# Split-precision operands packed into idle contraction rows: attention scores and the half-height FFN tile

A Trainium2 kernel in raw Bass, reviewed for correctness before it was run.

## The reference

~~~python
import numpy as np
import jax
import jax.numpy as jnp
def _softmax(x, axis=-1):
    return jax.nn.softmax(x, axis=axis)
def _gelu(x):
    return jax.nn.gelu(x, approximate=True)
def _silu(x):
    return jax.nn.silu(x)
def _sigmoid(x):
    return jax.nn.sigmoid(x)
def _layernorm(x, axis=-1, eps=1e-05):
    m = jnp.mean(x, axis=axis, keepdims=True)
    v = jnp.var(x, axis=axis, keepdims=True)
    return (x - m) / jnp.sqrt(v + eps)
def _scatter_add(tgt, idx, src, axis=0):
    return tgt.at[idx].add(src)
def _segment_sum(src, seg, n):
    return jax.ops.segment_sum(src, seg, n)
kernel_name = 'mk_flamingo_gated_d1_seqx_r4_7792cc'
def setup_inputs(seed: int=0):
    np.random.seed(seed)
    _w = jnp.asarray
    def _rec_inputs():
        import jax
        import jax.numpy as jnp
        _rk = jax.random.key(seed)
        x = -0.0003929 + 0.9999 * jax.random.normal(jax.random.fold_in(_rk, 1), (16, 128, 1024), jnp.float32)
        _lenS = 128 - jax.random.randint(jax.random.fold_in(_rk, 7), (16,), 0, max(1, 128 // 4) + 1, jnp.int32)
        _lenS2 = 128 - jax.random.randint(jax.random.fold_in(_rk, 8), (16,), 0, max(1, 128 // 4) + 1, jnp.int32)
        _ctx_4096P = jax.random.normal(jax.random.fold_in(_rk, 11), (16, 16, 1024), jnp.float32)
        _ctx_4096c = jax.random.dirichlet(jax.random.fold_in(_rk, 511), 0.3 * jnp.ones((16,), jnp.float32), (16, 128))
        _ctx_4096t = jnp.einsum('bsk,bkd->bsd', _ctx_4096c, _ctx_4096P)
        _ctx_4096t = _ctx_4096t * jax.lax.rsqrt(jnp.mean(jnp.square(_ctx_4096t)) + 1e-12) * 0.953939
        ctx_4096 = 2.81802e-05 + 1.00001 * (_ctx_4096t + 0.3 * jax.random.normal(jax.random.fold_in(_rk, 611), (16, 128, 1024), jnp.float32))
        _g = jax.random.normal(jax.random.fold_in(_rk, 9001), (2, 1), jnp.float32)
        _g = jnp.sign(_g) * jnp.maximum(jnp.abs(_g), 1.0) + (_g == 0) * 1.0
        g_xattn = _g[0]
        g_ffn = _g[1]
        return (x, ctx_4096, g_xattn, g_ffn)
    x, ctx_4096, g_xattn, g_ffn = _rec_inputs()
    def _L0_xattn_setup():
        import jax, jax.numpy as jnp
        import numpy as np
        EMBED = 1024
        HEADS = 32
        GROUP = 4
        KV_HEADS = HEADS // GROUP
        HEAD_DIM = EMBED // HEADS
        B, S = (2, 512)
        key = jax.random.key(seed)
        ks = jax.random.split(key, 7)
        scale = 0.02
        return {'queries': jax.random.normal(ks[0], (B, S, EMBED), dtype=jnp.float32), 'keys': jax.random.normal(ks[1], (B, S, EMBED), dtype=jnp.float32), 'values': jax.random.normal(ks[2], (B, S, EMBED), dtype=jnp.float32), 'Wq': jax.random.normal(ks[3], (EMBED, EMBED), dtype=jnp.float32) * scale, 'Wk': jax.random.normal(ks[4], (EMBED, KV_HEADS * HEAD_DIM), dtype=jnp.float32) * scale, 'Wv': jax.random.normal(ks[5], (EMBED, KV_HEADS * HEAD_DIM), dtype=jnp.float32) * scale, 'Wo': jax.random.normal(ks[6], (EMBED, EMBED), dtype=jnp.float32) * scale}
    _L0_xattn_all = _L0_xattn_setup()
    _L0_xattn_in = {k: v for k, v in _L0_xattn_all.items() if k in ('Wq', 'Wk', 'Wv', 'Wo')}
    del _L0_xattn_all
    def _L0_ffn_setup():
        import jax, jax.numpy as jnp
        import numpy as np
        D = 1024
        F = 2752
        B, S = (4, 512)
        key = jax.random.key(seed)
        k_x, k_g, k_u, k_d = jax.random.split(key, 4)
        scale = 0.02
        return {'x': jax.random.normal(k_x, (B, S, D), dtype=jnp.float32), 'W_gate': jax.random.normal(k_g, (F, D), dtype=jnp.float32) * scale, 'W_up': jax.random.normal(k_u, (F, D), dtype=jnp.float32) * scale, 'W_down': jax.random.normal(k_d, (D, F), dtype=jnp.float32) * scale}
    _L0_ffn_all = _L0_ffn_setup()
    _L0_ffn_in = {k: v for k, v in _L0_ffn_all.items() if k in ('W_gate', 'W_up', 'W_down')}
    del _L0_ffn_all
    return {'x': x, 'ctx_4096': ctx_4096, 'g_xattn': g_xattn, 'g_ffn': g_ffn, 'L0_xattn_Wq': _L0_xattn_in['Wq'], 'L0_xattn_Wk': _L0_xattn_in['Wk'], 'L0_xattn_Wv': _L0_xattn_in['Wv'], 'L0_xattn_Wo': _L0_xattn_in['Wo'], 'L0_ffn_W_gate': _L0_ffn_in['W_gate'], 'L0_ffn_W_up': _L0_ffn_in['W_up'], 'L0_ffn_W_down': _L0_ffn_in['W_down']}
def reference(x, ctx_4096, g_xattn, g_ffn, L0_xattn_Wq, L0_xattn_Wk, L0_xattn_Wv, L0_xattn_Wo, L0_ffn_W_gate, L0_ffn_W_up, L0_ffn_W_down):
    import jax
    import jax.numpy as jnp
    def _L0_xattn_ref(queries, keys, values, Wq, Wk, Wv, Wo):
        import jax, jax.numpy as jnp
        import numpy as np
        EMBED = 1024
        HEADS = 32
        GROUP = 4
        KV_HEADS = HEADS // GROUP
        HEAD_DIM = EMBED // HEADS
        B, S = (2, 512)
        b, s, _ = queries.shape
        q = (queries @ Wq).reshape(b, s, KV_HEADS, GROUP, HEAD_DIM)
        k = (keys @ Wk).reshape(b, s, KV_HEADS, HEAD_DIM)
        v = (values @ Wv).reshape(b, s, KV_HEADS, HEAD_DIM)
        scale = 1.0 / jnp.sqrt(jnp.asarray(HEAD_DIM, dtype=q.dtype))
        scores = jnp.einsum('bqhgd,bkhd->bhgqk', q, k) * scale
        attn = jax.nn.softmax(scores, axis=-1)
        out = jnp.einsum('bhgqk,bkhd->bqhgd', attn, v)
        out = out.reshape(b, s, EMBED)
        return out @ Wo
    def _L0_ffn_ref(x, W_gate, W_up, W_down):
        import jax, jax.numpy as jnp
        import numpy as np
        D = 1024
        F = 2752
        B, S = (4, 512)
        out_shape = x.shape[:-1] + (W_down.shape[0],)
        xt = x.reshape(-1, x.shape[-1])
        up = xt @ W_up.T
        gate = jax.nn.silu(xt @ W_gate.T)
        y = gate * up @ W_down.T
        return y.reshape(out_shape)
    x = x + jnp.tanh(g_xattn[0]) * _L0_xattn_ref(_layernorm(x, axis=-1), ctx_4096, ctx_4096, L0_xattn_Wq, L0_xattn_Wk, L0_xattn_Wv, L0_xattn_Wo)
    x = x + jnp.tanh(g_ffn[0]) * _L0_ffn_ref(_layernorm(x, axis=-1), L0_ffn_W_gate, L0_ffn_W_up, L0_ffn_W_down)
    return x
_drawn_inputs = setup_inputs
def setup_inputs(seed=0):
    import zlib
    import numpy as np
    out = dict(_drawn_inputs(seed))
    spreads = {}
    factors = {}
    for name, (base, spread) in spreads.items():
        noise = np.random.default_rng([zlib.crc32(name.encode()), seed]).standard_normal(out[name].shape)
        drawn = base * np.exp(spread * noise) if base else spread * noise
        out[name] = jnp.asarray(drawn.astype(out[name].dtype))
    for name, factor in factors.items():
        out[name] = (out[name] * factor).astype(out[name].dtype)
    return out
~~~

## The kernel before

This version passed the check below.

Parts that the change does not touch are left out, as marked.

~~~python
from contextlib import ExitStack
import concourse.bass as bass
from concourse import mybir
P = 128
BATCH, SEQ, D = 16, 128, 1024
HEADS, KV_HEADS, HD = 32, 8, 32
GQ = HEADS // KV_HEADS
F = 2752
EPS = 1e-5
SCALE = float(HD) ** -0.5
TOK = 512
NB = TOK // SEQ
NG = BATCH // NB
K8 = D // P
HALF = 512
NH = D // HALF
NQ = D // P
NKV = 2 * KV_HEADS * HD // P
FT = -(-F // P)
FR = F % P
MIX = FT - 2
NC = NQ + NKV + 2 * FT - 1
WKV, WFF = NQ, NQ + NKV
CS = 4
NO = D // P
NR = NO + FT
RS = 4
UNITS = NB * NH * GQ
PAIRS = UNITS // 2
BLOCKS = 4
TR_BANKS = (1, 0, 2, 3)
CHUNKS = FT // 2
YN = NB * NH
LOOPS = 4
STEPS = UNITS + 5
COL_STEP = {4: 1, 5: 3, 6: 8, 7: 10, 8: 16, 9: 18, 10: 33, 11: 34}
ROW_STEP = {0: 5, 1: 14, 2: 19, 3: 22}
def q_bank(i):
    return 3 + i if i < 2 else 6 + i % 2
def gate_tile(f):
    return WFF + 2 * f - (1 if f > MIX else 0)
def extra_slot(i):
    if i < 2:
# ... lines 44 to 47 left out
ACT = mybir.ActivationFunctionType
ALU = mybir.AluOpType
AX_X = mybir.AxisListType.X
def gated_cross_attention_ffn(nc, x, ctx_t, wc, wr, g_xattn, g_ffn, out):
    with ExitStack() as ctx:
# ... lines 53 to 67 left out
        wc_raw, _ = sb("wc_raw", [P, 2, K8 * P])
        wr_h, _ = sb("wr_h", [P, RS, D], F32R)
        wr_l, _ = sb("wr_l", [P, RS, D], F32R)
        wr_raw, _ = sb("wr_raw", [P, D])
        kc_h, _ = sb("kc_h", [P, 2, TOK], F32R)
        kc_l, _ = sb("kc_l", [P, 2, TOK], F32R)
        vc_h, _ = sb("vc_h", [P, NB, 2 * P], F32R)
        vc_l, _ = sb("vc_l", [P, NB, 2 * P], F32R)
        qo_h, o_qh = sb("qo_h", [P, 2 * GQ, TOK], F32R)
        qo_l, o_ql = sb("qo_l", [P, 2 * GQ, TOK], F32R)
        h_h = at("h_h", [P, 4, TOK], F32R, o_qh)
        h_l = at("h_l", [P, 4, TOK], F32R, o_ql)
        wx_h = at("wx_h", [P, 2, K8, P], F32R, o_qh + 4 * TOK * 4)
        wx_l = at("wx_l", [P, 2, K8, P], F32R, o_ql + 4 * TOK * 4)
# ... lines 82 to 84 left out
        xn, o_kb = sb("xn", [P, NB, D])
        kb_h = at("kb_h", [P, NB, HALF], F32R, o_kb)
        kb_l = at("kb_l", [P, NB, HALF], F32R, o_kb + 8192)
        ct_h = at("ct_h", [P, 2, K8, P], F32R, o_kb)
        ct_l = at("ct_l", [P, 2, K8, P], F32R, o_kb + 8192)
# ... lines 90 to 94 left out
        sg = at("sg", [P, 2, HALF], F32, o_pb)
        hf = at("hf", [P, 2, HALF], F32, o_pb + 4096)
        wo_raw = at("wo_raw", [P, 2, D], F32, o_pb)
        kn, _ = sb("kn", [P, 2, 2 * P])
# ... lines 99 to 109 left out
        ps = ctx.enter_context(nc.psum_tensor("ps", [P, 8, HALF], F32))
        def sem(name):
            return ctx.enter_context(nc.semaphore(name))
# ... lines 113 to 180 left out
        def _(sp):
            def load_wc(g, i, last, src=None):
                sp.wait_ge(wc_lo, wcn(g, i, last) - (0 if i == 0 else 1))
                sp.dma_start(wc_raw[:, i % 2, :], wc[i] if src is None else src).then_inc(wc_in[i % 2], 16)
            def load_wr(g, i, src=None):
                if i > 0:
                    sp.wait_ge(wr_lo, g * NR + (i if i != 7 else 5))
                sp.dma_start(wr_raw[:, :], wr[i] if src is None else src).then_inc(wr_in, 16)
            def load_ct(G, b, src):
                if b >= 2:
                    sp.wait_ge(ct_lo, G * NB + (b - 1))
                sp.dma_start(ct_raw[:, b % 2, :], src).then_inc(ct_in[b % 2], 16)
            def body(g, last):
                for i in (4, 5):
# ... lines 195 to 212 left out
                src = x[g * NB:(g + 1) * NB] if last else x[bass.ds(g * NB, NB), :, :]
                sp.dma_start(x1[:, :, :], src.rearrange("t p n -> p t n")).then_inc(x1_in, 16)
                load_wr(g, 7)
                if not last:
# ... lines 217 to 221 left out
                if not last:
                    sp.wait_ge(kv_done, g * NB + 2 * NB)
                    src = x[bass.ds(g * NB + NB, NB), :, :]
                    sp.dma_start(xn[:, :, :], src.rearrange("t p n -> p t n")).then_inc(xn_in, 16)
                with sp.Fori(0, LOOPS) as i:
                    for c in range(4):
# ... lines 228 to 261 left out
            for i in (2, 3):
                load_wc(0, i, False)
            with sp.Fori(0, NG - 1) as g:
                body(g, False)
            body(NG - 1, True)
            sp.wait_ge(stored, 16 * NB * NG + 1)
        @block.gpsimd
        def _(pool):
# ... lines 270 to 281 left out
            def body(g, last):
                pool.wait_ge(xt1_done, g * 8 + 8)
                pool.wait_ge(kv_done, g * NB + NB)
                pool.sem_inc(passed, 1)
                for buf in (kb_h, kb_l, vp_h, vp_l):
                    ins = nc.gpsimd.memset(buf[:, :, :].bitcast(F32) if buf in (kb_h, kb_l)
                                           else buf[:, :, :, :].bitcast(F32), 0.0)
                ins.then_inc(kb_zero, 1)
                for n in range(UNITS):
                    pool.wait_ge(inverted, g * UNITS + (n + 1))
                    p = pb[:, n % 4, :].rearrange("p (j k) -> p j k", j=4)
                    r = bass.AP(rinv, (n % 4) * 4, [[16, P], [1, 4], [0, P]])
                    nc.gpsimd.tensor_tensor(p, p, r, ALU.mult).then_inc(normed, 1)
                for t in range(NB):
                    rsqrt(g, t, mv2, g * (2 * NB) + (NB + t + 1), rs2)
# ... lines 297 to 301 left out
            with pool.Fori(0, NG - 1) as g:
                body(g, False)
            body(NG - 1, True)
        @block.scalar
        def _(act):
            def copy(out, in_, scale=1.0):
                return nc.scalar.activation(out, in_, ACT.Copy, scale=scale)
            def split_wc(g, i, last, extra=0):
                act.wait_ge(wc_in[i % 2], wc_arrived(g, i, last) + extra)
                copy(column_slot(i)[0], wc_raw[:, i % 2, :].rearrange("p (k m) -> p k m", k=K8)).then_inc(wc_hi, 1)
            def split_wr(g, i, extra=0):
                if i in (5, 6):
                    act.wait_ge(wo_in[i - 5], g * 16 + 16)
                    copy(wr_h[:, i % RS, :], wo_raw[:, i - 5, :]).then_inc(wr_hi, 1)
                else:
                    act.wait_ge(wr_in, g * (16 * (NR - 2)) + 16 * (i + 1 if i < 5 else i - 1) + extra)
                    copy(wr_h[:, i % RS, :], wr_raw[:, :]).then_inc(wr_hi, 1)
            def split_ct(G, b):
                act.wait_ge(ct_in[b % 2], ct_arrived(G, b))
                if b >= 2:
                    act.wait_ge(kv_done, G * NB + (b - 1))
                copy(ct_h[:, b % 2, :, :], ct_raw[:, b % 2, :].rearrange("p (k m) -> p k m", k=K8)).then_inc(ct_hi, 1)
            def kv_out(G, b):
                act.wait_ge(kv_done, G * NB + (b + 1))
                if b >= 2:
                    act.wait_ge(kt_done, G * NB + (b - 1))
                copy(kn[:, b % 2, :], ps[:, b % 2, 0:2 * P]).then_inc(k_nat, 1)
                copy(vc_h[:, b, :], ps[:, b % 2, 2 * P:4 * P]).then_inc(v_hi, 1)
            def kt_out(G, b):
                act.wait_ge(kt_done, G * NB + (b + 1))
                copy(kc_h[:, :, b * P:(b + 1) * P],
                     ps[:, 2 + b % 2, 0:2 * P].rearrange("p (a m) -> p a m", a=2)).then_inc(k_hi, 1)
            def xt_out(G, t, h, done, hi, bank):
                act.wait_ge(done, G * 8 + (2 * t + h + 1))
                copy(xt_h[:, 4 * h:4 * h + 4, t * P:(t + 1) * P],
                     ps[:, bank, :].rearrange("p (k m) -> p k m", k=4)).then_inc(hi, 1)
            def q_out(g, i):
                act.wait_ge(wc_used, used(g, i))
                copy(qo_h[:, i, :], ps[:, q_bank(i), :], SCALE).then_inc(q_hi, 1)
            def pt_out(g, n):
                m, gi = n // 2, n % 2
                act.wait_ge(pt_done, g * UNITS + (n + 1))
                if m >= 2:
                    act.wait_ge(pv_done, g * PAIRS + (m - 1))
                copy(pt_h[:, m % 2, :, gi * P:(gi + 1) * P],
                     ps[:, 3 + n % 2, :].rearrange("p (j q) -> p j q", j=4)).then_inc(pt_hi, 1)
            def exps(g, n):
                act.wait_ge(maxed, g * UNITS + (n + 1))
                if n >= 4:
                    act.wait_ge(pt_done, g * UNITS + (n - 3))
                for j in range(4):
                    ins = nc.scalar.activation(pb[:, n % 4, j * P:(j + 1) * P], ps[:, n % 3, j * P:(j + 1) * P],
                                               ACT.Exp, bias=nmx[:, n % 4, j:j + 1],
                                               accum_out=sums[:, n % 4, j:j + 1])
                ins.then_inc(exped, 1)
            def o_out(g, m):
                k, b = m // NB, m % NB
                act.wait_ge(pv_done, g * PAIRS + (m + 1))
                copy(qo_h[:, 2 * k:2 * k + 2, b * P:(b + 1) * P],
                     ps[:, 5, 0:2 * P].rearrange("p (g q) -> p g q", g=2)).then_inc(o_hi, 1)
            def hidden(g, f, fi, before, after):
                s = f % 2
                rows = P if f != MIX else FR
                act.wait_ge(wc_used, used(g, gate_tile(f)) + fi * 8)
                act.wait_ge(up_free, g * FT + (f + (1 if f < MIX else 2)) + fi * 4)
                if f == MIX:
                    nc.scalar.activation(sg[0:FR, 0, :], ps[0:FR, 0, :], ACT.Silu)
                    copy(sg[0:FR, 1, :], ps[FR:P, 0, :]).then_inc(gate_free, 1)
                else:
                    nc.scalar.activation(sg[:, s, :], ps[:, 2 * s, :], ACT.Silu).then_inc(gate_free, 1)
                before()
                act.wait_ge(up_free, g * FT + (f + 3) + fi * 4)
                copy(h_h[0:rows, f % 4, :], hf[0:rows, s, :]).then_inc(h_hi, 1)
                after()
            def body(g, last):
# ... lines 377 to 400 left out
                G = g + 1
# ... lines 402 to 433 left out
                with act.Fori(0, LOOPS) as i:
                    for c in range(4):
# ... lines 436 to 440 left out
                        hidden(g, c, i, before, after)
                for f in range(4 * LOOPS, FT):
                    def before(f=f):
                        if f < MIX:
                            split_wr(g, 8 + f)
                            split_wc(g, 16 + 2 * f, last)
                        else:
                            if not last:
                                split_wc(G, f - MIX, False)
                            split_wr(g, 8 + f)
                    def after(f=f):
# ... lines 452 to 454 left out
                if not last:
                    for q in range(2 * NB):
                        xt_out(G, q // 2, q % 2, xt1_done, xt1_hi, TR_BANKS[q % 4])
                        if q in (3, 5):
                            split_wc(G, 2 + q // 5, False)
            split_ct(0, 0)
            for i in range(NKV):
                act.wait_ge(kv_in[i], 16)
                copy(wc_h[:, i, :, :], kv_raw[:, i, :].rearrange("p (k m) -> p k m", k=K8)).then_inc(wc_hi, 1)
            split_ct(0, 1)
            act.wait_ge(gates_in, 32)
            nc.scalar.activation(tg[:, :], gates[:, :], ACT.Tanh).then_inc(tg_ready, 1)
            act.wait_ge(tg_ready, 1)
            copy(tg[:, :], tg[:, :]).then_inc(gate_free, 2)
            def xt1(t):
                for h in range(2):
# ... lines 471 to 479 left out
            kt_out(0, 1)
            split_wc(0, 0, False)
            xt1(2)
            xt1(3)
            split_wc(0, 1, False)
            kv_out(0, 3)
            kt_out(0, 2)
            kt_out(0, 3)
            split_wc(0, 2, False)
            split_wc(0, 3, False)
            with act.Fori(0, NG - 1) as g:
                body(g, False)
            body(NG - 1, True)
        @block.vector
        def _(dve):
            def minus(out, whole, hi):
                return nc.vector.tensor_tensor(out, whole, hi.bitcast(F32), ALU.subtract)
            def split_wc(g, i, last, extra=0):
                dve.wait_ge(wc_hi, wcn(g, i, last) + 1 + extra)
                hi, lo = column_slot(i)
                minus(lo, wc_raw[:, i % 2, :].rearrange("p (k m) -> p k m", k=K8), hi).then_inc(wc_lo, 1)
            def split_wr(g, i, extra=0):
                dve.wait_ge(wr_hi, g * NR + (i + 1) + extra)
                raw = wo_raw[:, i - 5, :] if i in (5, 6) else wr_raw[:, :]
                minus(wr_l[:, i % RS, :], raw, wr_h[:, i % RS, :]).then_inc(wr_lo, 1)
            def split_ct(G, b):
                dve.wait_ge(ct_hi, G * NB + (b + 1))
                minus(ct_l[:, b % 2, :, :], ct_raw[:, b % 2, :].rearrange("p (k m) -> p k m", k=K8),
                      ct_h[:, b % 2, :, :]).then_inc(ct_lo, 1)
            def v_out(G, b):
                dve.wait_ge(v_hi, G * NB + (b + 1))
                minus(vc_l[:, b, :], ps[:, b % 2, 2 * P:4 * P], vc_h[:, b, :]).then_inc(v_lo, 1)
            def k_out(G, b):
                dve.wait_ge(k_hi, G * NB + (b + 1))
                minus(kc_l[:, :, b * P:(b + 1) * P], ps[:, 2 + b % 2, 0:2 * P].rearrange("p (a m) -> p a m", a=2),
                      kc_h[:, :, b * P:(b + 1) * P]).then_inc(k_lo, 1)
            def xt_out(G, t, h, hi, lo, bank):
                dve.wait_ge(hi, G * 8 + (2 * t + h + 1))
                where = (slice(None), slice(4 * h, 4 * h + 4), slice(t * P, (t + 1) * P))
                minus(xt_l[where], ps[:, bank, :].rearrange("p (k m) -> p k m", k=4), xt_h[where]).then_inc(lo, 1)
            def q_out(g, i):
                dve.wait_ge(q_hi, g * NQ + (i + 1))
                nc.vector.scalar_tensor_tensor(qo_l[:, i, :], ps[:, q_bank(i), :], SCALE, qo_h[:, i, :].bitcast(F32),
                                               ALU.mult, ALU.subtract).then_inc(q_lo, 1)
            def build_kb(g, a, b):
                for kb, kc in ((kb_h, kc_h), (kb_l, kc_l)):
                    for j in range(4):
                        rows = slice(j * HD, (j + 1) * HD)
                        ins = nc.vector.tensor_copy(kb[rows, b, j * P:(j + 1) * P],
                                                    kc[rows, a, b * P:(b + 1) * P].bitcast(F32))
                ins.then_inc(kb_built, 1)
            def build_vp(g, m):
                a, b = m // NB // 2, m % NB
                for vp, vc in ((vp_h, vc_h), (vp_l, vc_l)):
                    dst = bass.AP(vp, (m % 2) * 4 * P, [[8 * P, P], [P + HD, 4], [1, HD]])
                    ins = nc.vector.tensor_copy(dst, vc[:, b, a * P:(a + 1) * P].rearrange("p (j d) -> p j d", j=4).bitcast(F32))
                ins.then_inc(vp_built, 1)
            def row_max(g, n):
                dve.wait_ge(s_done, g * UNITS + (n + 1))
                nc.vector.tensor_reduce(nmx[:, n % 4, :], ps[:, n % 3, :].rearrange("p (j k) -> p j k", j=4),
                                        AX_X, ALU.max, negate=True).then_inc(maxed, 1)
            def invert(g, n):
                dve.wait_ge(exped, g * UNITS + (n + 1))
                nc.vector.reciprocal(rinv[:, n % 4, :], sums[:, n % 4, :]).then_inc(inverted, 1)
            def pt_out(g, n):
                m, gi = n // 2, n % 2
                dve.wait_ge(pt_hi, g * UNITS + (n + 1))
                where = (slice(None), m % 2, slice(None), slice(gi * P, (gi + 1) * P))
                minus(pt_l[where], ps[:, 3 + n % 2, :].rearrange("p (j q) -> p j q", j=4), pt_h[where]).then_inc(pt_lo, 1)
            def o_out(g, m):
                k, b = m // NB, m % NB
                dve.wait_ge(o_hi, g * PAIRS + (m + 1))
                where = (slice(None), slice(2 * k, 2 * k + 2), slice(b * P, (b + 1) * P))
                minus(qo_l[where], ps[:, 5, 0:2 * P].rearrange("p (g q) -> p g q", g=2), qo_h[where]).then_inc(o_lo, 1)
            def stats(G, t, src, counted, done):
                for h in range(2):
                    ins = nc.vector.bn_stats(st[:, t % 2, 6 * h:6 * h + 6], src[:, t, h * HALF:(h + 1) * HALF])
                ins.then_inc(counted, 1)
                dve.wait_ge(counted, G * NB + (t + 1))
                dve.sem_inc(passed, 1)
                nc.vector.bn_aggr(mv[:, t, :], st[:, t % 2, :]).then_inc(done, 1)
            def normalise(G, t, dst, src, rs, done):
                dve.wait_ge(rs, G * NB + (t + 1))
                nc.vector.tensor_scalar(dst, src, mv[:, t, 0:1], rstd[:, t:t + 1],
                                        ALU.subtract, ALU.mult).then_inc(done, 1)
            def hidden(g, f, fi, before, after):
                s = f % 2
                rows = P if f != MIX else FR
                dve.wait_ge(gate_free, g * FT + (f + 3) + fi * 4)
                if f == MIX:
                    nc.vector.tensor_tensor(hf[0:FR, s, :], sg[0:FR, 0, :], sg[0:FR, 1, :], ALU.mult).then_inc(up_free, 1)
                    before()
                else:
                    before()
                    dve.wait_ge(wc_used, used(g, gate_tile(f) + 1) + fi * 8)
                    nc.vector.tensor_tensor(hf[:, s, :], sg[:, s, :], ps[:, 2 * s + 1, :], ALU.mult).then_inc(up_free, 1)
                dve.wait_ge(h_hi, g * FT + (f + 1) + fi * 4)
                minus(h_l[0:rows, f % 4, :], hf[0:rows, s, :], h_h[0:rows, f % 4, :]).then_inc(h_lo, 1)
                after()
            def add_y(g, c, fi, ids=range(YN)):
                for idx in ids:
                    t, d = idx // NH, idx % NH
                    dve.wait_ge(y_done, g * (CHUNKS * YN) + (c * YN + idx + 1) + fi * (2 * YN))
                    place = x1[:, t, d * HALF:(d + 1) * HALF]
                    nc.vector.scalar_tensor_tensor(place, ps[:, 4 + idx % 4, :], tg[:, 1:2], place,
                                                   ALU.mult, ALU.add).then_inc(y_free, 1)
            def body(g, last):
                dve.wait_ge(kb_zero, g + 1)
                dve.wait_ge(k_lo, g * NB + NB)
                dve.wait_ge(v_lo, g * NB + NB)
                for b in range(NB):
                    build_kb(g, 0, b)
                build_vp(g, 0)
                build_vp(g, 1)
                for i in (0, 1):
                    q_out(g, i)
                for n in range(STEPS + 1):
                    k, r = n // 8, n % 8
                    if 1 <= n < UNITS + 1:
# ... lines 599 to 616 left out
                    if n >= 11 and n % 2 == 1 and n <= 17:
                        b = (n - 11) // 2
                        dve.wait_ge(s_done, g * UNITS + (8 + 2 * b + 2))
                        build_kb(g, 1, b)
                for e in range(4):
# ... lines 622 to 624 left out
                G = g + 1
                dve.wait_ge(x1_in, g * 16 + 16)
                for t in range(NB):
                    dve.wait_ge(o_done, g * NB + (t + 1))
                    for d in range(NH):
                        place = x1[:, t, d * HALF:(d + 1) * HALF]
                        nc.vector.scalar_tensor_tensor(place, ps[:, 2 * t + d, :], tg[:, 0:1], place,
                                                       ALU.mult, ALU.add).then_inc(x1_add, 1)
                    dve.wait_ge(x1_add, g * YN + (2 * t + 2))
                    stats(g, t, x1, st2, mv2)
# ... lines 635 to 704 left out
                else:
# ... lines 706 to 710 left out
                    add_y(g, 10, 0, (0, 1))
                    split_wc(G, 2, False)
                    xt1(2)
                    add_y(g, 10, 0, (2, 3))
                    xt1(3)
                    split_wc(G, 3, False)
                    add_y(g, 10, 0, (4, 5, 6, 7))
            nc.vector.memset(st[:, 0, :], 0.0).then_inc(up_free, 2)
            nc.vector.memset(st[:, 1, :], 0.0).then_inc(y_free, 4)
            dve.wait_ge(up_free, 2)
            dve.wait_ge(y_free, 4)
            split_ct(0, 0)
            for i in range(NKV):
                dve.wait_ge(wc_hi, i + 1)
                minus(wc_l[:, i, :, :], kv_raw[:, i, :].rearrange("p (k m) -> p k m", k=K8),
                      wc_h[:, i, :, :]).then_inc(wc_lo, 1)
            split_ct(0, 1)
# ... lines 728 to 745 left out
            k_out(0, 1)
            split_wc(0, 0, False)
            xt1(2)
            xt1(3)
            split_wc(0, 1, False)
            v_out(0, 3)
            k_out(0, 2)
            k_out(0, 3)
            split_wc(0, 2, False)
            split_wc(0, 3, False)
            with dve.Fori(0, NG - 1) as g:
                body(g, False)
            body(NG - 1, True)
        @block.tensor
        def _(pe):
            def three(out, w_h, w_l, m_h, m_l, first, last):
                pe.matmul(out, w_h, m_h, start=first, stop=False)
                pe.matmul(out, w_h, m_l, start=False, stop=False)
                return pe.matmul(out, w_l, m_h, start=False, stop=last)
            def column_tile(out, i, ks):
                hi, lo = column_slot(i)
                for k in ks:
                    ins = three(out, hi[:, k, :], lo[:, k, :], xt_h[:, k, :], xt_l[:, k, :],
                                k == 0, k == K8 - 1)
                return ins
            def q_tile(g, i, ks):
                if ks[0] == 0:
                    pe.wait_ge(wc_lo, wcn(g, i, False) + 1)
                    if i >= 4:
                        pe.wait_ge(q_lo, g * NQ + (i - 1))
                ins = column_tile(ps[:, q_bank(i), :], i, ks)
                if ks[-1] == K8 - 1:
                    ins.then_inc(wc_used, 1)
            def scores(g, n):
                k, b, gi = n // 8, n % 8 // 2, n % 2
                a, iq = k // 2, 2 * k + gi
                pe.wait_ge(q_lo, g * NQ + (iq + 1))
                pe.wait_ge(kb_built, g * (2 * NB) + (a * NB + b + 1))
                if n >= 3:
                    pe.wait_ge(exped, g * UNITS + (n - 2))
                toks = slice(b * P, (b + 1) * P)
                three(ps[:, n % 3, :], qo_h[:, iq, toks], qo_l[:, iq, toks], kb_h[:, b, :], kb_l[:, b, :],
                      True, True).then_inc(s_done, 1)
            def transpose_p(g, n):
                pe.wait_ge(normed, g * UNITS + (n + 1))
                if n >= 2:
                    pe.wait_ge(pt_lo, g * UNITS + (n - 1))
                for j in range(4):
                    ins = pe.transpose(ps[:, 3 + n % 2, j * P:(j + 1) * P], pb[:, n % 4, j * P:(j + 1) * P], ident[:, :])
                ins.then_inc(pt_done, 1)
            def weigh_values(g, m):
                pe.wait_ge(pt_lo, g * UNITS + (2 * m + 2))
                pe.wait_ge(vp_built, g * PAIRS + (m + 1))
                if m >= 1:
                    pe.wait_ge(o_lo, g * PAIRS + m)
                for j in range(4):
                    ins = three(ps[:, 5, 0:2 * P], vp_h[:, m % 2, j, :], vp_l[:, m % 2, j, :],
                                pt_h[:, m % 2, j, :], pt_l[:, m % 2, j, :], j == 0, j == 3)
                ins.then_inc(pv_done, 1)
            def o_part(e, t, d):
                toks, cols = slice(t * P, (t + 1) * P), slice(d * HALF, (d + 1) * HALF)
                return three(ps[:, 2 * t + d, :], qo_h[:, e, toks], qo_l[:, e, toks],
                             wr_h[:, e % RS, cols], wr_l[:, e % RS, cols], e == 0, e == NO - 1)
            def kv(G, b):
                pe.wait_ge(ct_lo, G * NB + (b + 1))
                if b >= 2:
                    pe.wait_ge(v_lo, G * NB + (b - 1))
                for k in range(K8):
                    ins = three(ps[:, b % 2, :].rearrange("p (s m) -> p s m", s=CS),
                                ct_h[:, b % 2, k, :], ct_l[:, b % 2, k, :], wc_h[:, :, k, :], wc_l[:, :, k, :],
                                k == 0, k == K8 - 1)
                ins.then_inc(kv_done, 1)
            def kt(G, b):
                pe.wait_ge(k_nat, G * NB + (b + 1))
                if b >= 2:
                    pe.wait_ge(k_lo, G * NB + (b - 1))
                for a in range(2):
                    ins = pe.transpose(ps[:, 2 + b % 2, a * P:(a + 1) * P], kn[:, b % 2, a * P:(a + 1) * P], ident[:, :])
                ins.then_inc(kt_done, 1)
            def xt(src, h, bank, done):
                for c in range(4):
                    k = 4 * h + c
                    ins = pe.transpose(ps[:, bank, c * P:(c + 1) * P], src[:, k * P:(k + 1) * P], ident[:, :])
                ins.then_inc(done, 1)
            def gate_up(g, f, fi, last):
                s = f % 2
                for u in range(2):
                    i = gate_tile(f) + u
                    pe.wait_ge(wc_lo, wcn(g, i, last) + 1 + fi * 8)
                    pe.wait_ge(up_free if u else gate_free, g * FT + (f + 1) + fi * 4)
                    if not last and f < 2 and f + u > 0:
                        pe.wait_ge(k_lo if f else v_lo, g * NB + (2 * NB - (1 if f and not u else 0)))
                    column_tile(ps[:, 2 * s + u, :], i, range(K8)).then_inc(wc_used, 1)
            def y_part(c, idx, us):
                t, d = idx // NH, idx % NH
                toks, cols = slice(t * P, (t + 1) * P), slice(d * HALF, (d + 1) * HALF)
                for u in us:
                    s, r = (2 * c + u) % 4, FR if 2 * c + u == MIX else P
                    ins = three(ps[:, 4 + idx % 4, :], h_h[0:r, s, toks], h_l[0:r, s, toks],
                                wr_h[0:r, s, cols], wr_l[0:r, s, cols], u == 0, u == 1)
                return ins
            def down(g, c, fi, ids=range(YN)):
                if ids[0] == 0:
                    pe.wait_ge(wr_lo, g * NR + (NO + 2 * c + 2) + fi * 4)
                    pe.wait_ge(h_lo, g * FT + (2 * c + 2) + fi * 4)
                for idx in ids:
                    pe.wait_ge(y_free, g * (CHUNKS * YN) + (c * YN + idx + 1) + fi * (2 * YN))
                    y_part(c, idx, (0, 1)).then_inc(y_done, 1)
            def body(g, last):
                pe.wait_ge(xt1_lo, g * 8 + 8)
                pe.wait_ge(k_lo, g * NB + NB)
                q_tile(g, 0, range(K8))
                pe.wait_ge(y_free, g * (CHUNKS * YN) + 4)
                q_tile(g, 1, range(K8))
                for n in range(STEPS):
                    k, r = n // 8, n % 8
                    if k < 3 and r < 7:
                        lo, hi = r * 16 // 7, (r + 1) * 16 // 7
                        for i in range(2):
                            ks = [w - 8 * i for w in range(lo, hi) if w // 8 == i]
                            if ks:
                                q_tile(g, 2 * k + 2 + i, ks)
# ... lines 868 to 871 left out
                    if k == 3:
                        if r == 0:
                            pe.wait_ge(o_lo, g * PAIRS + PAIRS // 2)
                            pe.wait_ge(q_lo, g * NQ + NQ)
                        if r % NH == 0:
                            pe.wait_ge(wr_lo, g * NR + (r // NH + 1))
# ... lines 878 to 889 left out
                for e in range(4):
                    for d in range(NH):
                        ins = o_part(e, 2, d)
                    ins.then_inc(o_first, 1)
                for t in range(NB):
                    for e in range(4, NO):
                        if t == 0:
                            pe.wait_ge(wr_lo, g * NR + (e + 1))
                        for d in range(NH):
                            ins = o_part(e, t, d)
                    ins.then_inc(o_done, 1)
                G = g + 1
                def xt2(t):
# ... lines 903 to 909 left out
                if not last:
                    pe.wait_ge(wc_lo, wcn(g, WKV + 3, False) + 1)
                    pe.wait_ge(x1_add, g * YN + 2)
                    kv(G, 0)
# ... lines 914 to 939 left out
                down(g, 9, 0)
                pe.wait_ge(wc_lo, wcn(g, gate_tile(MIX), last) + 1)
                pe.wait_ge(gate_free, g * FT + (MIX + 1))
                column_tile(ps[:, 0, :], gate_tile(MIX), range(K8)).then_inc(wc_used, 1)
                gate_up(g, FT - 1, 0, last)
                if not last:
                    def xt1(t):
                        pe.wait_ge(xn1_ready, g * NB + (NB + t + 1))
                        for h in range(2):
                            q = 2 * t + h
                            if q == 1:
                                pe.wait_ge(gate_free, g * FT + (MIX + 3))
                            elif q == 2:
                                pe.wait_ge(gate_free, g * FT + (MIX + 4))
                            elif q == 3:
                                pe.wait_ge(up_free, g * FT + (MIX + 4))
                            elif q >= 4:
                                pe.wait_ge(xt1_lo, g * 8 + (8 + q - 3))
# ... lines 958 to 965 left out
                else:
                    pe.wait_ge(wr_lo, g * NR + (NR - 1))
                    pe.wait_ge(h_lo, g * FT + (FT - 1))
                    for idx in range(4):
                        pe.wait_ge(y_free, g * (CHUNKS * YN) + ((CHUNKS - 1) * YN + idx + 1))
                        y_part(CHUNKS - 1, idx, (0,))
                    pe.wait_ge(wr_lo, g * NR + NR)
                    pe.wait_ge(h_lo, g * FT + FT)
                    for idx in range(4):
                        y_part(CHUNKS - 1, idx, (1,)).then_inc(y_done, 1)
                    down(g, CHUNKS - 1, 0, (4, 5, 6, 7))
            def xt1_first(t):
# ... lines 978 to 996 left out
            with pe.Fori(0, NG - 1) as g:
                body(g, False)
            body(NG - 1, True)
def kernel(x, ctx_4096, g_xattn, g_ffn, L0_xattn_Wq, L0_xattn_Wk, L0_xattn_Wv, L0_xattn_Wo,
           L0_ffn_W_gate, L0_ffn_W_up, L0_ffn_W_down):
    import numpy as np
    import concourse.bacc as bacc
    from concourse.bass_utils import run_bass_kernel_spmd
    def columns(w):
        n = w.shape[1] // P
        return w.reshape(K8, P, n, P).transpose(2, 1, 0, 3).reshape(n, P, K8 * P)
    def heads(w):
        return w.reshape(D, 2, 4, GQ, HD).transpose(0, 1, 3, 2, 4).reshape(D, D)
    wq, wk, wv, wo = (np.asarray(w) for w in (L0_xattn_Wq, L0_xattn_Wk, L0_xattn_Wv, L0_xattn_Wo))
    wg, wu, wd = np.asarray(L0_ffn_W_gate).T, np.asarray(L0_ffn_W_up).T, np.asarray(L0_ffn_W_down).T
    whole = MIX * P
    order = np.r_[0:whole, F - FR:F, whole:F - FR]
    wg, wu, wd = wg[:, order], wu[:, order], wd[order]
    def gate_and_up(lo, hi):
        tiles = np.stack([columns(wg[:, lo:hi]), columns(wu[:, lo:hi])], axis=1)
        return tiles.reshape(-1, P, K8 * P)
    mix = columns(np.concatenate([wg[:, whole:whole + FR], wu[:, whole:whole + FR]], axis=1))
    wc = np.concatenate([columns(heads(wq)), columns(np.concatenate([wk, wv], axis=1)),
                         gate_and_up(0, whole), mix, gate_and_up(whole + FR, F)], axis=0)
    wo_rows = heads(wo.T).T.reshape(NO, P, D)
    pad = np.zeros((P - FR, D), wd.dtype)
    wd_rows = np.concatenate([wd[:whole + FR], pad, wd[whole + FR:]], axis=0).reshape(FT, P, D)
    wr = np.concatenate([wo_rows, wd_rows], axis=0)
    ctx_t = np.asarray(ctx_4096).reshape(BATCH, SEQ, K8, P).transpose(0, 3, 2, 1).reshape(BATCH, P, K8 * SEQ)
    nc = bacc.Bacc("TRN2", target_bir_lowering=False, num_devices=1)
    given = {"x": np.asarray(x), "ctx_t": ctx_t, "wc": wc, "wr": wr,
             "g_xattn": np.asarray(g_xattn), "g_ffn": np.asarray(g_ffn)}
    arrays, args = {}, []
    for name, a in given.items():
        a = np.ascontiguousarray(a)
        arrays[f"in_{name}"] = a
        args.append(nc.dram_tensor(f"in_{name}", a.shape, mybir.dt.from_np(a.dtype), kind="ExternalInput").ap())
    out = nc.dram_tensor("out", (BATCH, SEQ, D), F32, kind="ExternalOutput").ap()
    gated_cross_attention_ffn(nc, *args, out)
    r = run_bass_kernel_spmd(nc, [arrays], core_ids=[0])
    return r.results[0]["out"]
~~~

## The change

The kernel emulates fp32 products with float32r hi and lo parts, which costs three matmuls per product. Where an operand uses only half of the 128 contraction rows, the change puts the lo part of the stationary data in the other half, so one matmul gives both hi·hi and lo·hi. For the scores, `qo_h` carries hi and lo of heads 0-1 and `qo_l` those of heads 2-3, with `kb_h` holding each key block twice, so a unit takes four 256-column matmuls instead of three of 512 columns. For the short FFN tile, the lo part of the hidden activations goes to rows 64-127 of `h_h`, and the `W_down` rows are duplicated on the host instead of zero padded.

~~~diff
--- before.py
+++ after.py
@@ -17,8 +17,9 @@
 NQ = D // P
 NKV = 2 * KV_HEADS * HD // P
 FT = -(-F // P)
 FR = F % P
+H2 = P // 2
 MIX = FT - 2
 NC = NQ + NKV + 2 * FT - 1
 WKV, WFF = NQ, NQ + NKV
 CS = 4
@@ -336,9 +337,10 @@
                 copy(xt_h[:, 4 * h:4 * h + 4, t * P:(t + 1) * P],
                      ps[:, bank, :].rearrange("p (k m) -> p k m", k=4)).then_inc(hi, 1)
             def q_out(g, i):
                 act.wait_ge(wc_used, used(g, i))
-                copy(qo_h[:, i, :], ps[:, q_bank(i), :], SCALE).then_inc(q_hi, 1)
+                copy(qo_h[0:H2, i, :], ps[0:H2, q_bank(i), :], SCALE)
+                copy(qo_l[H2:P, i, :], ps[H2:P, q_bank(i), :], SCALE).then_inc(q_hi, 1)
             def pt_out(g, n):
                 m, gi = n // 2, n % 2
                 act.wait_ge(pt_done, g * UNITS + (n + 1))
                 if m >= 2:
@@ -518,16 +520,21 @@
                 where = (slice(None), slice(4 * h, 4 * h + 4), slice(t * P, (t + 1) * P))
                 minus(xt_l[where], ps[:, bank, :].rearrange("p (k m) -> p k m", k=4), xt_h[where]).then_inc(lo, 1)
             def q_out(g, i):
                 dve.wait_ge(q_hi, g * NQ + (i + 1))
-                nc.vector.scalar_tensor_tensor(qo_l[:, i, :], ps[:, q_bank(i), :], SCALE, qo_h[:, i, :].bitcast(F32),
-                                               ALU.mult, ALU.subtract).then_inc(q_lo, 1)
+                for q, rows, others in ((qo_h, slice(0, H2), slice(H2, P)), (qo_l, slice(H2, P), slice(0, H2))):
+                    ins = nc.vector.scalar_tensor_tensor(q[others, i, :], ps[rows, q_bank(i), :], SCALE,
+                                                         q[rows, i, :].bitcast(F32), ALU.mult, ALU.subtract)
+                ins.then_inc(q_lo, 1)
             def build_kb(g, a, b):
-                for kb, kc in ((kb_h, kc_h), (kb_l, kc_l)):
-                    for j in range(4):
-                        rows = slice(j * HD, (j + 1) * HD)
-                        ins = nc.vector.tensor_copy(kb[rows, b, j * P:(j + 1) * P],
-                                                    kc[rows, a, b * P:(b + 1) * P].bitcast(F32))
+                for j in range(4):
+                    for half in range(2):
+                        rows = slice(half * H2 + j % 2 * HD, half * H2 + j % 2 * HD + HD)
+                        src = slice(j * HD, (j + 1) * HD)
+                        keys, cols = slice(b * P, (b + 1) * P), slice(j * P, (j + 1) * P)
+                        nc.vector.tensor_copy(kb_h[rows, b, cols], kc_h[src, a, keys].bitcast(F32))
+                        if rows == src:
+                            ins = nc.vector.tensor_copy(kb_l[rows, b, cols], kc_l[src, a, keys].bitcast(F32))
                 ins.then_inc(kb_built, 1)
             def build_vp(g, m):
                 a, b = m // NB // 2, m % NB
                 for vp, vc in ((vp_h, vc_h), (vp_l, vc_l)):
@@ -573,9 +580,10 @@
                     before()
                     dve.wait_ge(wc_used, used(g, gate_tile(f) + 1) + fi * 8)
                     nc.vector.tensor_tensor(hf[:, s, :], sg[:, s, :], ps[:, 2 * s + 1, :], ALU.mult).then_inc(up_free, 1)
                 dve.wait_ge(h_hi, g * FT + (f + 1) + fi * 4)
-                minus(h_l[0:rows, f % 4, :], hf[0:rows, s, :], h_h[0:rows, f % 4, :]).then_inc(h_lo, 1)
+                lo = h_l[:, f % 4, :] if f != MIX else h_h[FR:2 * FR, f % 4, :]
+                minus(lo, hf[0:rows, s, :], h_h[0:rows, f % 4, :]).then_inc(h_lo, 1)
                 after()
             def add_y(g, c, fi, ids=range(YN)):
                 for idx in ids:
                     t, d = idx // NH, idx % NH
@@ -783,10 +791,12 @@
                 pe.wait_ge(kb_built, g * (2 * NB) + (a * NB + b + 1))
                 if n >= 3:
                     pe.wait_ge(exped, g * UNITS + (n - 2))
                 toks = slice(b * P, (b + 1) * P)
-                three(ps[:, n % 3, :], qo_h[:, iq, toks], qo_l[:, iq, toks], kb_h[:, b, :], kb_l[:, b, :],
-                      True, True).then_inc(s_done, 1)
+                for q, cols in ((qo_h, slice(0, 2 * P)), (qo_l, slice(2 * P, 4 * P))):
+                    pe.matmul(ps[:, n % 3, cols], q[:, iq, toks], kb_h[:, b, cols], start=True, stop=False)
+                    ins = pe.matmul(ps[:, n % 3, cols], q[:, iq, toks], kb_l[:, b, cols], start=False, stop=True)
+                ins.then_inc(s_done, 1)
             def transpose_p(g, n):
                 pe.wait_ge(normed, g * UNITS + (n + 1))
                 if n >= 2:
                     pe.wait_ge(pt_lo, g * UNITS + (n - 1))
@@ -839,11 +849,15 @@
             def y_part(c, idx, us):
                 t, d = idx // NH, idx % NH
                 toks, cols = slice(t * P, (t + 1) * P), slice(d * HALF, (d + 1) * HALF)
                 for u in us:
-                    s, r = (2 * c + u) % 4, FR if 2 * c + u == MIX else P
-                    ins = three(ps[:, 4 + idx % 4, :], h_h[0:r, s, toks], h_l[0:r, s, toks],
-                                wr_h[0:r, s, cols], wr_l[0:r, s, cols], u == 0, u == 1)
+                    s, bank = (2 * c + u) % 4, ps[:, 4 + idx % 4, :]
+                    if 2 * c + u == MIX:
+                        pe.matmul(bank, h_h[:, s, toks], wr_h[:, s, cols], start=True, stop=False)
+                        ins = pe.matmul(bank, h_h[0:FR, s, toks], wr_l[0:FR, s, cols], start=False, stop=False)
+                    else:
+                        ins = three(bank, h_h[:, s, toks], h_l[:, s, toks],
+                                    wr_h[:, s, cols], wr_l[:, s, cols], u == 0, u == 1)
                 return ins
             def down(g, c, fi, ids=range(YN)):
                 if ids[0] == 0:
                     pe.wait_ge(wr_lo, g * NR + (NO + 2 * c + 2) + fi * 4)
@@ -1018,10 +1032,10 @@
     mix = columns(np.concatenate([wg[:, whole:whole + FR], wu[:, whole:whole + FR]], axis=1))
     wc = np.concatenate([columns(heads(wq)), columns(np.concatenate([wk, wv], axis=1)),
                          gate_and_up(0, whole), mix, gate_and_up(whole + FR, F)], axis=0)
     wo_rows = heads(wo.T).T.reshape(NO, P, D)
-    pad = np.zeros((P - FR, D), wd.dtype)
-    wd_rows = np.concatenate([wd[:whole + FR], pad, wd[whole + FR:]], axis=0).reshape(FT, P, D)
+    short = wd[whole:whole + FR]
+    wd_rows = np.concatenate([wd[:whole], short, short, wd[whole + FR:]], axis=0).reshape(FT, P, D)
     wr = np.concatenate([wo_rows, wd_rows], axis=0)
     ctx_t = np.asarray(ctx_4096).reshape(BATCH, SEQ, K8, P).transpose(0, 3, 2, 1).reshape(BATCH, P, K8 * SEQ)
     nc = bacc.Bacc("TRN2", target_bir_lowering=False, num_devices=1)
     given = {"x": np.asarray(x), "ctx_t": ctx_t, "wc": wc, "wr": wr,
~~~

## The check

The check is the build for the chip, then a run in the instruction-level simulator with its race detector on. The run must end, and the outputs must be finite and agree with the reference within bounds. The ways it can end:

A. it passes
B. a data race: two accesses to the same memory (SBUF, PSUM or DRAM) that nothing orders, a PSUM bank conflict among them
C. a semaphore race: a wait that different increments can meet, or an increment or clear that is not ordered with a wait and can change what the wait sees
D. deadlock or hang: instructions wait on each other for ever, whether the build finds the cycle, the simulator stops, or the run times out
E. NaN or inf turns up in an output or on the way
F. wrong values: finite, but they differ from the reference by more than the check allows
G. a read of memory that was never written or still holds another tile's data, or an access out of bounds
H. the build refuses the kernel: no space, an operand or instruction that the hardware rules do not allow, or a check of the builder such as low-precision accumulation
I. the chip stops the program with an error

## The review, before the run

**Score layout.**
- After `q_out`, `qo_h` rows 0-63 hold hi of heads 0-1. Rows 64-127 hold `ps[0:64]*SCALE - qo_h[0:64]`, the lo of the same heads.
- `qo_l` rows 64-127 hold hi of heads 2-3, and rows 0-63 hold their lo.
- `build_kb` writes `kb_h` at rows `half * H2 + j % 2 * HD` from source rows `j * HD`. Head 0 goes to rows 0 and 64, head 1 to 32 and 96, head 2 to 0 and 64, head 3 to 32 and 96. Each lands in its own column block.
- `rows == src` holds for (j, half) = (0,0), (1,0), (2,1), (3,1). So `kb_l` is non-zero only against the hi half of the stationary operand.
- The terms are hi·hi + lo·hi + hi·lo, the same three as before. The remaining cells are zero from the GpSimd memset, ordered by `dve.wait_ge(kb_zero, g + 1)`.

**PSUM in `scores`.** The two halves share bank `n % 3`. The second `start=True` clears the has-written bits of the whole bank, but the first half has already had its accumulating matmul. The Trainium skill's PSUM page says that only bits are cleared and data stays. `transpose_p` already packs four outputs per bank. `s_done` is raised once per unit, by the last matmul, so counts are unchanged.

**Engines now crossing on `qo_h` and `qo_l`.** This deserves the least trust: ACT now writes part of `qo_l`, and DVE part of `qo_h`.
- Within a tile: both ACT copies precede `q_hi`, DVE waits `q_hi`, and PE waits `q_lo`. An increment on only the last of several instructions is the pattern `exps` already uses.
- Against `o_out`: ACT overwrites all rows of `qo_h` after `pv_done`. That follows the scores, which waited for `q_lo` and hence for DVE's write. DVE's `o_out` on `qo_l` follows `q_hi`.
- Against the previous group's `h_l` (and `wx_l`): DVE write, then `h_lo` or `wc_lo`, then the PE read, then the later `q_tile` raising `wc_used`, then ACT. The chain is closed by PE program order. `qo_h` has the mirror chain through `q_hi`.
- PSUM q banks: DVE reads only after both ACT reads.

**`build_kb` reuse.** The rebuild for a=1 waits `s_done >= 8 + 2b + 2`, the last a=0 unit of that b. The final `ins` is the j=3 `kb_l` copy, the last instruction in program order. `kb_built` still counts one per call.

**Short FFN tile.**
- FR = 64, MIX = 20, slot 0. `wd_rows` has 2560 + 64 + 64 + 128 = 2816 = 22·128 rows, and tile 20 is `short, short`.
- DVE writes `h_h[64:128, 0]`, last used by f = 16 and read by `down` for c = 8. DVE waits `h_hi` count 21. ACT raised that after `wc_used` for the MIX tile, which PE issues after `down(g, 9, 0)`. The slot is free.
- The full-height matmul gives hi·W_hi + lo·W_hi; the second, over `0:FR`, gives hi·W_lo. MIX is u = 0 of chunk 10, so `start=True` is right, and f = 21 continues and closes the sum.
- PE waits `h_lo` 22 in `down` and 21 in the last-group path. Both cover f = 20.
- `hidden` inside the loop uses f = 0-3 only, so the MIX branch is never taken with an offset.

**Hardware rules.** Shifted writes are 32 rows at 0/32/64/96 or 64 rows at 0/64. Inputs of each DVE instruction start in the same quadrant. The old `copy(sg[0:FR, 1, :], ps[FR:P, 0, :])` already moved 64 rows on ACT. Each `scalar_tensor_tensor` has one PSUM input. Outputs consumed by float32r matmuls are still written as F32R. The score matmul outputs are 256 columns within one bank.

**Uninitialised reads and hangs.** All 128 rows of every packed operand are written before use. No semaphore count or wait value changed, and no new wait was added.

**Same-engine hazards.** The two DVE halves in `q_out` touch disjoint regions, and so do the `build_kb` copies.

Chances: A 88%, B 4%, C 1%, D 1%, E 1%, F 2%, G 1%, H 2%, I 0%.

Forecast: A

## The result

The version passed the check.

## An earlier try

An earlier version of this change failed with a data race:

~~~text
PsumBankConflict: PSUM bank conflict (core 0): PE WRITE(ps) and the earlier PE WRITE(ps) both use PSUM bank 0, partitions 0-31, and nothing orders them: the earlier instruction is PE instruction #192 and engine PE is only synchronized with PE instructions through #160. PSUM collision: two Tensor Engine matmuls from different row tiles (stationary operands at SBUF partitions 0 and 64, tiling mode 64x128) write the same PSUM bank quadrant (partitions 0-127 and 0-127) without ordering. The PE array runs different row tiles of one tiling mode concurrently; on trn2 this is NRT error 1004 (PSUM_COLLISION) at 4 or more fp32 columns per matmul and silently wrong sums at 1-2 columns. Order the two with a semaphore wait, or put them on different banks. (neuron-cc's scheduler fences such pairs, in a pass concourse does not run; Tile serializes the accesses to each PSUM bank.)
Prior Instruction I-4923 :  PE Matmult out=[dt.float32@ps_set:[[4096, 128], [1, 256]]] in=[dt.float32r@kb_l_73_set:[[2048, 64], [1, 256]], dt.float32r@qo_h_62_set:[[4096, 64], [1, 128]]] start_tensor_calc=False stop_tensor_calc=True tile_size=(64, 128) tile_position=(0, 0) 
[cut]
~~~

From that version to this one:

~~~diff
--- before.py
+++ after.py
@@ -786,21 +786,21 @@
                     ins.then_inc(wc_used, 1)
             def scores(g, n):
                 k, b, gi = n // 8, n % 8 // 2, n % 2
                 a, iq = k // 2, 2 * k + gi
                 pe.wait_ge(q_lo, g * NQ + (iq + 1))
                 pe.wait_ge(kb_built, g * (2 * NB) + (a * NB + b + 1))
                 if n >= 3:
                     pe.wait_ge(exped, g * UNITS + (n - 2))
                 toks = slice(b * P, (b + 1) * P)
-                for q, rows, cols in ((qo_h, slice(0, H2), slice(0, 2 * P)), (qo_l, slice(H2, P), slice(2 * P, 4 * P))):
+                for q, cols in ((qo_h, slice(0, 2 * P)), (qo_l, slice(2 * P, 4 * P))):
                     pe.matmul(ps[:, n % 3, cols], q[:, iq, toks], kb_h[:, b, cols], start=True, stop=False)
-                    ins = pe.matmul(ps[:, n % 3, cols], q[rows, iq, toks], kb_l[rows, b, cols], start=False, stop=True)
+                    ins = pe.matmul(ps[:, n % 3, cols], q[:, iq, toks], kb_l[:, b, cols], start=False, stop=True)
                 ins.then_inc(s_done, 1)
             def transpose_p(g, n):
                 pe.wait_ge(normed, g * UNITS + (n + 1))
                 if n >= 2:
                     pe.wait_ge(pt_lo, g * UNITS + (n - 1))
                 for j in range(4):
                     ins = pe.transpose(ps[:, 3 + n % 2, j * P:(j + 1) * P], pb[:, n % 4, j * P:(j + 1) * P], ident[:, :])
                 ins.then_inc(pt_done, 1)
             def weigh_values(g, m):
~~~

## Which parts matter

Each of these was run through the same check:

- the change without its part at lines 340 to 340 (from `copy(qo_h[:, i, :], ps[:, q_bank(i), :], SCALE).then_inc(q_hi, 1)`) of the kernel before: read memory that it had not written, or went out of bounds ("RuntimeError: Attempt to read data for sbuf tensor qo_l_63 (id: 20) accessed memory that's uninitialized")
- the change without its part at lines 787 to 788 (from `three(ps[:, n % 3, :], qo_h[:, iq, toks], qo_l[:, iq, toks], kb_h[:, b`) of the kernel before: gave wrong values ("output 0 (16, 128, 1024): relative error 2.546e-02 (under 2e-2 is asked for); farthest at (13, 116, 143): 1.2862294912338257 for 1.4366167783737183")
- the change without its part at lines 843 to 1023 (from `s, r = (2 * c + u) % 4, FR if 2 * c + u == MIX else P`) of the kernel before: passed the check

## Why

**Row tiles in `scores`.** This is the riskiest place, and the earlier try decides it. There the `kb_l` matmuls took 64 rows each, at `slice(0, H2)` and `slice(H2, P)`. The tool reported "two Tensor Engine matmuls from different row tiles (stationary operands at SBUF partitions 0 and 64, tiling mode 64x128)" in one bank. PE program order did not count as ordering.

The final text reads `q[:, iq, toks]` and `kb_l[:, b, cols]` over all 128 rows, so no second row tile remains. The short FFN tile still has a 64-row matmul, `h_h[0:FR, s, toks]`, but it starts at partition 0 and `y_part` has no partner at 64.

**Why full height is also correct.** The extra rows multiply the lo half of the stationary operand by `kb_l` cells that are meant to be zero. `build_kb` writes `kb_l` only under `if rows == src`, and GpSimd zeroes the rest before `dve.wait_ge(kb_zero, g + 1)`. Row placement depends on `j` and `half`, not on `a`, so the a=1 rebuild overwrites the same cells. Writing `kb_l` in both halves would only add a lo·lo term, while `kb_l` cells left unzeroed would feed stale data (neither run).

**Order of the two groups in one bank.** The `kb_h` and `kb_l` matmuls of the first 256 columns finish before the second `start=True`. Issuing both `kb_h` matmuls first would let the second `start` clear the first group's bits, and its `kb_l` matmul would then overwrite instead of add (not run).

**Crossed writers in `q_out`.** ACT now writes `qo_l[H2:P]` and DVE writes `qo_h[H2:P]`. DVE waits `q_hi`, raised by the second ACT copy, and PE waits `q_lo`. ACT's write into memory shared with `h_l` and `wx_l` follows `wc_used`, which PE raises after its matmuls that read them.

The run without the ACT part stopped on uninitialised `qo_l`. DVE then reads rows 64-127 of `qo_l`, which nobody had written.

**Score layout.** The run with the old `three(...)` gave wrong values. By the code, column block 0 then also collects `qo_l` times `kb_h`, so head 0's score gains head 2's query against head 0's keys.

**Short FFN tile.** FR = 64 and MIX = 20. DVE puts the lo part in `h_h[FR:2 * FR, 0, :]`, and the host puts `short` twice in that tile. The last-group path waits `h_lo` 21, which covers f = 20. DVE waits `h_hi` 21, which ACT raises after the MIX tile's `wc_used`, and PE issues that tile after `down(g, 9, 0)`.

**What the evidence does not settle.** The run without the `y_part` and `wd_rows` parts also passed. By the code it reads `h_l[0:64, 0]`, which this version does not write for f = 20, so it should hold the lo part of f = 16. An error of lo size in this one tile is therefore invisible to this check.

Wrong scores for every head reached only 2.546e-02 against a bound of 2e-2. The pass shows outputs within that bound and no race reported. That each term is right, the lo terms above all, rests on reading the code. The slot tables and some PE waits stand in lines left out.

## On a chip

The simulator pass leaves open whether the chip confirms the orderings and by how much the packing shortens the run; no chip run is shown. The second `start=True` in a shared bank relies on clearing bits and not data, which the Trainium skill's PSUM page reports as measured on trn2. The single `q_hi` increment after two ACT copies relies on ScalarE finishing in order; that page calls its queue strict FIFO.

## The review in hindsight

The forecast was right. The steps that carried it were the layout trace of `kb_l`, ending in "non-zero only against the hi half of the stationary operand", and the `q_hi`, `q_lo` and `wc_used` chains for the crossed writers. The run without the ACT part confirms that the crossed write to `qo_l` is needed.

There is one real gap. The "PSUM in `scores`" paragraph considered the has-written bits and the `s_done` count, and "Hardware rules" checked the columns and the bank of the matmul outputs. Neither asked whether matmuls on different row ranges could write one bank at the same time. That is where the earlier try failed, and the full-height `q[:, iq, toks]` is what avoids it. The remaining 64-row matmul in `y_part` should have been cleared on the same ground: it starts at partition 0 and has no partner at 64.

The review also did not weigh how little the check can see of a wrong lo term. The part run that passed shows this for the short FFN tile.

## What to carry to other kernels

When operands are packed into the halves of the contraction rows, list the row range of every matmul that writes each PSUM bank. Two row tiles of one tiling mode that write one bank quadrant can collide, and program order on the Tensor Engine does not separate them; the tool message asks for a semaphore wait or different banks. Full-height operands leave no second row tile, but then check that something zeroes the extra cells and that a rebuild does not write them. Where a split-precision term is moved, leave the part out and run the check: if it still passes, the check does not vouch for that term.
